# A change to a kernel

A Trainium2 kernel in Tile for eight cores. Each change is traced through the code before it is run; then its result is given, and at the end why.

## The inputs

From the reference program:

~~~python
kernel_name = 'mk_decoder_postln_d1_seqx_r8_105677'
~~~

The reference program's inputs, by name, type and shape, before any split over the cores:

~~~text
x: bfloat16 [32, 128, 128]
ctx_1024: bfloat16 [32, 128, 128]
L0_attn_wq: bfloat16 [16, 128, 8]
L0_attn_bq: bfloat16 [16, 1, 8]
L0_attn_wk: bfloat16 [16, 128, 8]
L0_attn_bk: bfloat16 [16, 1, 8]
L0_attn_wv: bfloat16 [16, 128, 8]
L0_attn_bv: bfloat16 [16, 1, 8]
L0_attn_wo: bfloat16 [128, 128]
L0_attn_bo: bfloat16 [128]
L0_xattn_Wk: bfloat16 [8, 8]
L0_xattn_Wq: bfloat16 [8, 8]
L0_xattn_Wv: bfloat16 [8, 8]
L0_xattn_Wo: bfloat16 [128, 128]
L0_ffn_W1: bfloat16 [512, 128]
L0_ffn_b1: bfloat16 [512]
L0_ffn_W2: bfloat16 [128, 512]
L0_ffn_b2: bfloat16 [128]
~~~

## The kernel

This version passes the check below.

~~~python
import numpy as np
import ml_dtypes
from concourse import mybir
import concourse.bass as bass
BF = mybir.dt.bfloat16
F32 = mybir.dt.float32
F16 = mybir.dt.float16
ACT = mybir.ActivationFunctionType
ALU = mybir.AluOpType
AX = mybir.AxisListType
SQ8 = float(1.0 / np.sqrt(8.0))
EPS = 1e-5
def input_shard_spec():
    s = ("core_a", "core_b", "hbm")
    return {"x": (s, None, None), "ctx_1024": (s, None, None)}
def _consts():
    p = np.arange(128)
    ident = np.eye(128, dtype=np.float32)
    blk = ((p[:, None] // 8) == (p[None, :] // 8)).astype(np.float32)
    mask4 = (((p[:, None] // 8) % 4) == np.arange(4)[None, :]).astype(np.float32)
    cb = np.concatenate([ident, blk], axis=1).astype(ml_dtypes.bfloat16)
    cf = np.concatenate([ident, mask4], axis=1).astype(np.float32)
    return cb, cf
def kernel(tc, ins, outs):
    nc = tc.nc
    x, ctx = ins["x"], ins["ctx_1024"]
    out = outs[0]
    cb_np, cf_np = _consts()
    cb_d = nc.inline_tensor(cb_np, name="cb_tab")
    cf_d = nc.inline_tensor(cf_np, name="cf_tab")
    from contextlib import ExitStack
    es = ExitStack()
    cst = es.enter_context(tc.sbuf_pool(name="cst", bufs=1))
    wk2 = es.enter_context(tc.sbuf_pool(name="wk2", bufs=2))
    wk4 = es.enter_context(tc.sbuf_pool(name="wk4", bufs=4))
    ps_s = es.enter_context(tc.psum_pool(name="ps_s", bufs=3))
    ps_m = es.enter_context(tc.psum_pool(name="ps_m", bufs=1))
    def T(shape, dt, name):
        return cst.tile(shape, dt, name=name)
    x_sb = T([128, 4, 128], BF, "x_sb")
    ctx_sb = T([128, 4, 128], BF, "ctx_sb")
    blk_sb = T([128, 128], BF, "blk_sb")
    idf_sb = T([128, 128], F32, "idf_sb")
    mask4 = T([128, 4], F32, "mask4")
    wq_sb = T([128, 16, 8], BF, "wq_sb")
    wk_sb = T([128, 16, 8], BF, "wk_sb")
    wv_sb = T([128, 16, 8], BF, "wv_sb")
    bv_sb = T([128, 128], BF, "bv_sb")
    wo_sb = T([128, 128], BF, "wo_sb")
    xwo_sb = T([128, 128], BF, "xwo_sb")
    xw8 = T([8, 3, 8], BF, "xw8")
    w1_sb = T([128, 4, 128], BF, "w1_sb")
    b1_sb = T([128, 4], BF, "b1_sb")
    w2_sb = T([128, 512], BF, "w2_sb")
    b2_sb = T([128, 128], BF, "b2_sb")
    rows = T([128, 3, 128], BF, "rows")
    E0 = T([128, 512], BF, "E0")
    idb_t = T([128, 128], BF, "idb")
    idb = idb_t[:]
    idf = idf_sb[:]
    blk = blk_sb[:]
    PE_, ACT_, DVE_, POOL_, SP_ = (mybir.EngineType.PE, mybir.EngineType.Activation, mybir.EngineType.DVE,
                                   mybir.EngineType.Pool, mybir.EngineType.SP)
    def psb(shape, dt, name):
        return ps_s.tile(shape, dt, name=name, tag="s")
    M = [ps_m.tile([128, 512], F32, name=f"M{i}") for i in range(2)]
    def bfv(i, lo, n):
        return M[i][:, lo:lo + n // 2].bitcast(BF)
    ms = tc.manual_schedule(engines={PE_, ACT_, DVE_, POOL_, SP_})
    ms.__enter__()
    xr = x[:, :, :].rearrange("b t d -> t b d")
    nc.sync.dma_start(x_sb[:, 0:1, :], xr[:, 0:1, :])
    nc.sync.dma_start(wq_sb[:], ins["L0_attn_wq"][:, :, :].rearrange("h d e -> d h e"))
    nc.sync.dma_start(wk_sb[:], ins["L0_attn_wk"][:, :, :].rearrange("h d e -> d h e"))
    nc.sync.dma_start(x_sb[:, 1:4, :], xr[:, 1:4, :])
    nc.sync.dma_start(wv_sb[:], ins["L0_attn_wv"][:, :, :].rearrange("h d e -> d h e"))
    nc.sync.dma_start(bv_sb[:], ins["L0_attn_bv"][:, :, :].rearrange("h o e -> (h o e)").partition_broadcast(128))
    nc.sync.dma_start(wo_sb[:], ins["L0_attn_wo"][:, :])
    nc.sync.dma_start(ctx_sb[:], ctx[:, :, :].rearrange("b t d -> t b d"))
    nc.sync.dma_start(xw8[:, 0, :], ins["L0_xattn_Wk"][:, :])
    nc.sync.dma_start(xw8[:, 1, :], ins["L0_xattn_Wq"][:, :])
    nc.sync.dma_start(xw8[:, 2, :], ins["L0_xattn_Wv"][:, :])
    nc.sync.dma_start(blk_sb[:], cb_d[:, 128:256])
    nc.sync.dma_start(xwo_sb[:], ins["L0_xattn_Wo"][:, :])
    nc.sync.dma_start(w1_sb[:], ins["L0_ffn_W1"][:, :].rearrange("(c p) d -> p c d", p=128))
    nc.sync.dma_start(w2_sb[:], ins["L0_ffn_W2"][:, :])
    nc.sync.dma_start(idf_sb[:], cf_d[:, 0:128])
    nc.sync.dma_start(b1_sb[:], ins["L0_ffn_b1"][:].rearrange("(c p) -> p c", p=128))
    nc.sync.dma_start(b2_sb[:], ins["L0_ffn_b2"][:].partition_broadcast(128))
    warm = T([128, 1], F32, "warm")
    nc.vector.memset(warm[:], 0.0)
    nc.vector.memset(E0[:], 0.0)
    nc.vector.memset(E0[0:1, :], 1.0)
    nc.vector.memset(rows[:], 0.0)
    wdump = T([128, 1], F32, "wdump")
    nc.scalar.activation(wdump[:], warm[:], ACT.Exp)
    nc.gpsimd.memset(idb, 0.0)
    nc.gpsimd.affine_select(out=idb, in_=idb, compare_op=ALU.not_equal, fill=1.0, base=0,
                            pattern=[[-1, 128]], channel_multiplier=1)
    nc.gpsimd.dma_start(mask4[:], cf_d[:, 128:132])
    for i, nm in enumerate(("L0_attn_bq", "L0_attn_bk")):
        nc.gpsimd.dma_start(rows[0:1, i, :], ins[nm][:, :, :].rearrange("h o e -> o (h e)"))
    nc.gpsimd.dma_start(rows[0:1, 2, :], ins["L0_attn_bo"][:].unsqueeze(0))
    nhalf = T([128, 4], F32, "nhalf")
    nc.gpsimd.memset(nhalf[:], -0.5)
    eps4 = T([128, 4], F32, "eps4")
    nc.gpsimd.memset(eps4[:], EPS)
    V9 = T([128, 4, 16, 9], BF, "V9")
    C9 = T([128, 4, 16, 9], BF, "C9")
    nc.gpsimd.memset(V9[:, :, :, 8:9], 1.0)
    nc.gpsimd.memset(C9[:, :, :, 8:9], 1.0)
    r255 = T([1, 128], F32, "r255")
    nc.gpsimd.memset(r255[:], 1.0 / 255.0)
    r127 = T([2, 128], F32, "r127")
    nc.gpsimd.memset(r127[:], 1.0 / 127.0)
    neg = T([128, 512], F16, "neg")
    nc.gpsimd.memset(neg[:], -1536.0)
    c1536 = T([128, 1], F32, "c1536")
    nc.gpsimd.memset(c1536[:], 1536.0)
    wq2 = wq_sb[:].rearrange("p h e -> p (h e)")
    wk2_ = wk_sb[:].rearrange("p h e -> p (h e)")
    wv2 = wv_sb[:].rearrange("p h e -> p (h e)")
    xT = T([128, 512], BF, "xT")
    Qm = T([128, 4, 512], BF, "Qm")
    QT = T([128, 384], BF, "QT")
    KT = T([128, 512], BF, "KT")
    woT = T([128, 128], BF, "woT")
    ua = psb([128, 2, 512], F32, "ua")
    ub = psb([128, 2, 512], F32, "ub")
    uc = psb([128, 2, 512], F32, "uc")
    nwarm = [0]
    def filler(t, n):
        for _ in range(n):
            nc.tensor.matmul(t, E0[:, 0:128], E0[:, :], start=True, stop=True)
    filler(uc[:, 0, :], 5)
    b0 = slice(0, 128)
    x0T_ps = bfv(0, 0, 128)
    nc.tensor.transpose(x0T_ps, x_sb[:, 0, :], idb)
    nc.vector.tensor_copy(xT[:, b0], x0T_ps)
    nc.tensor.matmul(ua[:, 0, b0], rows[:, 0, :], E0[:, b0], start=True, stop=False)
    nc.tensor.matmul(ua[:, 0, b0], wq2, xT[:, b0], start=False, stop=True)
    for j in range(2):
        nc.vector.tensor_scalar(Qm[:, j, b0], ua[:, 0, b0], mask4[:, j:j + 1], None, ALU.mult)
    for j in range(2, 4):
        nc.scalar.activation(Qm[:, j, b0], ua[:, 0, b0], ACT.Copy, scale=mask4[:, j:j + 1])
    nc.tensor.matmul(ua[:, 1, b0], rows[:, 1, :], E0[:, b0], start=True, stop=False)
    nc.tensor.matmul(ua[:, 1, b0], wk2_, xT[:, b0], start=False, stop=True)
    nc.vector.tensor_copy(KT[:, b0], ua[:, 1, b0])
    KKm = T([128, 4, 512], BF, "KKm")
    x1 = T([128, 4, 128], BF, "x1")
    x1T = T([128, 4, 128], BF, "x1T")
    x2 = T([128, 4, 128], F32, "x2")
    x2b = T([128, 4, 128], F32, "x2b")
    stat = T([128, 2, 4], F32, "stat")
    wo2T = T([128, 128], BF, "wo2T")
    PT, units, On, OT, Ysb, rd, mv, rs = {}, {}, {}, {}, {}, {}, {}, {}
    def S(k):
        n, u = k // 2, k % 2
        t = units[k] = psb([128, 2, 4, 128], F32, "sc")
        bs = slice(128 * (n % 4), 128 * (n % 4) + 128)
        if n < 4:
            for g in (2 * u, 2 * u + 1):
                r = slice(32 * g, 32 * g + 32)
                nc.tensor.matmul(t[:, g % 2], KT[r, bs], Qm[r, :, bs], start=True, stop=True, tile_position=(32 * g, 0))
        else:
            for j in range(4):
                for g in (2 * u, 2 * u + 1):
                    r = slice(32 * g, 32 * g + 32)
                    nc.tensor.matmul(t[:, g % 2, j, :], KKm[r, j, bs], x1T[r, n - 4, :], start=True, stop=True,
                                     tile_position=(32 * g, 0))
    def Ex(k):
        n, u = k // 2, k % 2
        if u == 0:
            PT[n] = wk2.tile([128, 2, 8, 128], BF, name="PT", tag="PT")
        nc.scalar.activation(PT[n][:, u].rearrange("p h q -> p (h q)"),
                             units[k][:].rearrange("p a h q -> p (a h q)"), ACT.Exp, scale=SQ8)
    def AV(n):
        Vn = V9 if n < 4 else C9
        for h in range(16):
            nc.tensor.matmul(M[n % 2][:, 9 * h:9 * h + 9], PT[n][:, h // 8, h % 8, :], Vn[:, n % 4, h, :],
                             start=True, stop=True)
    def onorm(n):
        O = M[n % 2][:, 0:144].rearrange("p (h e) -> p h e", e=9)
        rd[n] = wk2.tile([128, 16], F32, name="rd", tag="rd")
        nc.vector.reciprocal(rd[n][:], O[:, :, 8])
        On[n] = wk2.tile([128, 16, 8], BF, name="On", tag="On")
        nc.vector.tensor_tensor(On[n][:], O[:, :, 0:8], rd[n][:].unsqueeze(2).to_broadcast([128, 16, 8]), ALU.mult)
    def OTt(n):
        nc.tensor.transpose(bfv(n % 2, 144, 128), On[n][:].rearrange("p h e -> p (h e)"), idb)
    def OTc(n):
        OT[n] = wk2.tile([128, 128], BF, name="OT", tag="OT")
        nc.vector.tensor_copy(OT[n][:], bfv(n % 2, 144, 128))
    def WO(n):
        Y = M[n % 2][:, 208:336]
        if n < 4:
            nc.tensor.matmul(Y, E0[:, 0:128], rows[:, 2, :], start=True, stop=False)
            nc.tensor.matmul(Y, xT[:, 128 * n:128 * n + 128], idb, start=False, stop=False)
            nc.tensor.matmul(Y, OT[n][:], woT[:], start=False, stop=True)
        else:
            nc.tensor.matmul(Y, x1T[:, n - 4, :], idb, start=True, stop=False)
            nc.tensor.matmul(Y, OT[n][:], wo2T[:], start=False, stop=True)
    def bn(n):
        Y = M[n % 2][:, 208:336]
        st = wk2.tile([128, 6], F32, name="st", tag="st")
        nc.vector.bn_stats(st[:], Y)
        mv[n] = wk2.tile([128, 2], F32, name="mv", tag="mv")
        nc.vector.bn_aggr(mv[n][:], st[:])
        ve = wk2.tile([128, 1], F32, name="ve", tag="ve")
        nc.gpsimd.tensor_tensor(ve[:], mv[n][:, 1:2], eps4[:, 0:1], ALU.add)
        rs[n] = wk2.tile([128, 1], F32, name="rs", tag="rs")
        nc.gpsimd.tensor_tensor(rs[n][:], ve[:], nhalf[:, 0:1], ALU.pow)
    def ycopy(n):
        Ysb[n] = wk2.tile([128, 128], F32, name="Ysb", tag="Ysb")
        nc.vector.tensor_copy(Ysb[n][:], M[n % 2][:, 208:336])
    def lnorm(n):
        if n < 4:
            nc.vector.tensor_scalar(x1[:, n, :], Ysb[n][:], mv[n][:, 0:1], rs[n][:, 0:1], ALU.subtract, ALU.mult)
        else:
            b = n - 4
            nc.vector.tensor_scalar(x2[:, b, :], Ysb[n][:], mv[n][:, 0:1], rs[n][:, 0:1], ALU.subtract, ALU.mult)
            nc.vector.tensor_reduce(stat[:, 0, b:b + 1], x2[:, b, :], AX.X, ALU.max)
            nc.vector.tensor_reduce(stat[:, 1, b:b + 1], x2[:, b, :], AX.X, ALU.min, negate=True)
            nc.gpsimd.tensor_tensor(x2b[:, b, :], x2[:, b, :], b2_sb[:], ALU.add)
    def xTt(n):
        nc.tensor.transpose(bfv(n % 2, 336, 128), x1[:, n, :], idb)
    def xTc(n):
        nc.vector.tensor_copy(x1T[:, n, :], bfv(n % 2, 336, 128))
    def rest_qk():
        for b in range(1, 4):
            nc.tensor.transpose(ub[:, 0, 0:192].bitcast(BF)[:, 128 * (b - 1):128 * b], x_sb[:, b, :], idb)
        nc.vector.tensor_copy(xT[:, 128:512], ub[:, 0, 0:192].bitcast(BF))
        nc.tensor.matmul(uc[:, 0, 0:384], rows[:, 0, :], E0[:, 0:384], start=True, stop=False)
        nc.tensor.matmul(uc[:, 0, 0:384], wq2, xT[:, 128:512], start=False, stop=True)
        nc.tensor.matmul(uc[:, 1, 0:384], rows[:, 1, :], E0[:, 0:384], start=True, stop=False)
        nc.tensor.matmul(uc[:, 1, 0:384], wk2_, xT[:, 128:512], start=False, stop=True)
        nc.vector.tensor_copy(QT[:], uc[:, 0, 0:384])
        for j in range(4):
            nc.vector.tensor_scalar(Qm[:, j, 128:256], QT[:, 0:128], mask4[:, j:j + 1], None, ALU.mult)
        nc.vector.tensor_copy(KT[:, 128:512], uc[:, 1, 0:384])
        for j in range(4):
            nc.gpsimd.tensor_scalar(Qm[:, j, 256:512], QT[:, 128:384], mask4[:, j:j + 1], 0.0, ALU.mult, ALU.add)
    def v_side():
        for b in range(4):
            nc.tensor.matmul(M[1][:, 128 * b:128 * b + 128], xT[:, 128 * b:128 * b + 128], wv2, start=True, stop=True)
        bvb = bv_sb[:].rearrange("p (h e) -> p h e", e=8)
        for b in range(4):
            nc.vector.tensor_tensor(V9[:, b, :, 0:8], M[1][:, 128 * b:128 * b + 128].rearrange("p (h e) -> p h e", e=8),
                                    bvb, ALU.add)
    def wo_side():
        nc.tensor.transpose(bfv(0, 0, 128), wo_sb[:], idb)
        nc.vector.tensor_copy(woT[:], bfv(0, 0, 128))
    cT = T([128, 512], BF, "cT")
    w8 = T([8, 3, 16, 8], BF, "w8")
    id8 = T([8, 16, 8], BF, "id8")
    BDM = T([128, 128], BF, "BDM")
    BDv = T([128, 128], BF, "BDv")
    KKT = T([128, 512], BF, "KKT")
    xwoT = T([128, 128], BF, "xwoT")
    r2 = lambda ap: ap.rearrange("p h e -> p (h e)")
    bc = lambda ap, n: ap.unsqueeze(1).to_broadcast([8, n, 8])
    def c_side_pool():
        nc.gpsimd.tensor_copy(id8[:], bc(idb[0:8, 0:8], 16))
        for i in range(3):
            nc.gpsimd.tensor_copy(w8[:, i], bc(xw8[:, i, :], 16))
        for b in range(4):
            nc.gpsimd.tensor_copy(C9[:, b, :, 0:8], ctx_sb[:, b, :].rearrange("p (h e) -> p h e", e=8))
    def c_side1():
        for b in range(4):
            nc.tensor.transpose(bfv(1, 0, 512)[:, 128 * b:128 * b + 128], ctx_sb[:, b, :], idb)
        nc.vector.tensor_copy(cT[:], bfv(1, 0, 512))
        nc.tensor.matmul(M[1][:, 256:384], r2(w8[:, 0]), r2(w8[:, 1]), start=True, stop=True)
        nc.tensor.matmul(M[1][:, 384:512], r2(id8[:]), r2(w8[:, 2]), start=True, stop=True)
        nc.vector.tensor_tensor(BDM[:], M[1][:, 256:384], blk, ALU.mult)
        nc.vector.tensor_tensor(BDv[:], M[1][:, 384:512], blk, ALU.mult)
    def c_side2():
        nc.tensor.matmul(M[1][:], BDM[:], cT[:], start=True, stop=True)
        nc.vector.tensor_copy(KKT[:], M[1][:])
        for j in range(4):
            nc.gpsimd.tensor_scalar(KKm[:, j, 0:256], KKT[:, 0:256], mask4[:, j:j + 1], 0.0, ALU.mult, ALU.add)
    def c_side3():
        for j in range(4):
            nc.gpsimd.tensor_scalar(KKm[:, j, 256:512], KKT[:, 256:512], mask4[:, j:j + 1], 0.0, ALU.mult, ALU.add)
    def xwo_1():
        nc.tensor.transpose(bfv(0, 0, 128), xwo_sb[:], idb)
        nc.vector.tensor_copy(xwoT[:], bfv(0, 0, 128))
    def xwo_2():
        nc.tensor.matmul(M[0][:, 0:128], BDv[:], xwoT[:], start=True, stop=True)
        nc.vector.tensor_copy(wo2T[:], M[0][:, 0:128])
    wm = T([128, 2], F32, "wm")
    wmm = T([2, 1], F32, "wmm")
    wmd = T([2, 2], F32, "wmd")
    sw = T([128, 2], F32, "sw")
    isw = T([128, 2], F32, "isw")
    b1f = T([128, 4], F32, "b1f")
    wsrc = (w1_sb[:].rearrange("p c d -> p (c d)"), w2_sb[:])
    wqa = [T([128, 512], F16, f"wqa{i}") for i in range(2)]
    wqq = [T([128, 512], BF, f"wqq{i}") for i in range(2)]
    wqT = [T([128, 4, 128], BF, f"wqT{i}") for i in range(2)]
    def wq_max(i):
        nc.vector.tensor_reduce(wm[:, i:i + 1], wsrc[i], AX.X, ALU.max, apply_absolute_value=True)
    def wq_s1():
        nc.tensor.transpose(M[1][0:2, 384:512], wm[:], idf)
        nc.vector.tensor_reduce(wmm[:], M[1][0:2, 384:512], AX.X, ALU.max)
        nc.vector.tensor_scalar(wmd[:], idf[0:2, 0:2], wmm[:, 0:1], None, ALU.mult)
    def wq_s2():
        nc.tensor.matmul(M[0][:, 400:402], r127[:], wmd[:], start=True, stop=True)
        nc.vector.tensor_scalar(sw[:], M[0][:, 400:402], 1e-8, None, ALU.max)
        nc.vector.reciprocal(isw[:], sw[:])
    def wq_a(i):
        nc.gpsimd.tensor_scalar(wqa[i][:], wsrc[i], isw[:, i:i + 1], 1536.0, ALU.mult, ALU.add)
    def wq_b(i):
        nc.vector.tensor_scalar(wqa[i][:], wqa[i][:], 1536.0 + 127.0, 1536.0 - 127.0, ALU.min, ALU.max)
    def wq_c(i):
        nc.gpsimd.tensor_scalar(wqq[i][:], wqa[i][:], -1536.0, 1.0, ALU.add, ALU.mult)
    def wq_t(i):
        for c in range(4):
            nc.tensor.transpose(bfv(i, 0, 512)[:, 128 * c:128 * c + 128], wqq[i][:, 128 * c:128 * c + 128], idb)
        nc.vector.tensor_copy(wqT[i][:].rearrange("p c d -> p (c d)"), bfv(i, 0, 512))
    def b1cast():
        nc.vector.tensor_copy(b1f[:], b1_sb[:])
    side = {
        0: [v_side, wo_side],
        1: [c_side1, c_side2],
        2: [xwo_1, xwo_2, c_side3, b1cast],
        3: [lambda: wq_max(0)],
        4: [lambda: wq_max(1)],
        5: [wq_s1],
        6: [wq_s2, lambda: wq_a(0), lambda: wq_a(1)],
        7: [lambda: wq_b(0), lambda: wq_c(0)],
        8: [lambda: wq_b(1), lambda: wq_c(1)],
    }
    S(0)
    S(1)
    rest_qk()
    c_side_pool()
    for n in range(0, 11):
        if n < 8:
            Ex(2 * n)
            Ex(2 * n + 1)
        pa, pb, pc = n - 1, n - 2, n - 3
        if 0 <= pa < 8:
            AV(pa)
        if 0 <= pc < 4:
            xTt(pc)
        if 0 <= pb < 8:
            bn(pb)
        if 0 <= pc < 4:
            xTc(pc)
        if 0 <= pa < 8:
            onorm(pa)
        if 2 * n + 2 < 16:
            S(2 * n + 2)
            S(2 * n + 3)
        if 0 <= pb < 8:
            ycopy(pb)
        if 0 <= pa < 8:
            OTt(pa)
            OTc(pa)
            WO(pa)
        if 0 <= pb < 8:
            lnorm(pb)
        for f in side.get(n, ()):
            f()
    wq_t(0)
    wq_t(1)
    w1T, w2T = wqT
    ms.__exit__(None, None, None)
    def pm(shape, dt, name):
        return psb(shape, dt, name)
    x2T_ps = psb([128, 512], F32, "x2T_ps")
    for b in range(4):
        nc.tensor.transpose(x2T_ps[:, 128 * b:128 * b + 128], x2[:, b, :], idf)
    def allreduce_max(st2, k):
        t_ps = psb([1, 2, 128], F32, f"gt_ps{k}")
        for i in range(2):
            nc.tensor.transpose(t_ps[:, i, :], st2[:, i:i + 1], idf)
        mine = T([1, 2], F32, f"gmine{k}")
        nc.vector.tensor_reduce(mine[:], t_ps[:], AX.X, ALU.max)
        every = T([1, 8, 2], F32, f"gevery{k}")
        with tc.collective(replica_groups=[list(range(8))], shared_outs=[every[:]], sems=1) as cc:
            inc = cc.remote_dma_broadcast_einops(every[:], mine[:], remote_sem=cc.sems[0], repeat="R p f -> S p R f")
            cc.wait_inc(cc.sems[0], inc, acquire=[every[:]])
        g_ps = psb([128, 8, 2], F32, f"g_ps{k}")
        nc.tensor.matmul(g_ps[:].rearrange("p r s -> p (r s)"), r255[:], every[:].rearrange("p r s -> p (r s)"), start=True, stop=True)
        g = T([128, 2], F32, f"g{k}")
        nc.vector.tensor_reduce(g[:], g_ps[:].rearrange("p r s -> p s r"), AX.X, ALU.max)
        s = T([128, 1], F32, f"s{k}")
        nc.vector.tensor_scalar(s[:], g[:, 0:1], g[:, 1:2], 1e-8, ALU.add, ALU.max)
        inv = T([128, 1], F32, f"inv{k}")
        nc.vector.reciprocal(inv[:], s[:])
        z = T([128, 1], F32, f"z{k}")
        nc.vector.tensor_scalar(z[:], g[:, 1:2], inv[:, 0:1], 255.0, ALU.mult, ALU.mult)
        z2 = T([128, 1], F32, f"z2{k}")
        nc.vector.tensor_scalar(z2[:], z[:], 0.0, 255.0, ALU.max, ALU.min)
        z16 = T([128, 1], F16, f"z16{k}")
        nc.vector.tensor_scalar(z16[:], z2[:], 1536.0, None, ALU.add)
        lo = T([128, 2], F32, f"lo{k}")
        nc.vector.tensor_scalar(lo[:, 0:1], z16[:], -1.0, 3072.0, ALU.mult, ALU.add)
        nc.vector.tensor_scalar(lo[:, 1:2], z16[:], -1.0, 3072.0 + 255.0, ALU.mult, ALU.add)
        sx = T([128, 1], F32, f"sx{k}")
        nc.vector.tensor_scalar(sx[:], s[:], sw[:, k:k + 1], None, ALU.mult)
        return inv, lo, sx
    st1 = T([128, 2], F32, "st1")
    nc.vector.tensor_reduce(st1[:], stat[:], AX.X, ALU.max)
    inv, lo, sx = allreduce_max(st1, 0)
    xa = T([128, 512], F16, "xa")
    nc.scalar.activation(xa[:], x2T_ps[:], ACT.Identity, bias=c1536[:, 0:1], scale=inv[:, 0:1])
    xq = T([128, 512], F16, "xq")
    nc.vector.tensor_scalar(xq[:], xa[:], lo[:, 0:1], lo[:, 1:2], ALU.max, ALU.min)
    h = T([128, 4, 512], BF, "h")
    mx = T([128, 512], BF, "mx")
    mn = T([128, 512], BF, "mn")
    for c in range(4):
        if c % 2 == 0:
            hp = psb([128, 2, 512], F32, "h_ps")
        nc.tensor.matmul(hp[:, c % 2, :], w1T[:, c, :], neg[:], start=True, stop=False)
        nc.tensor.matmul(hp[:, c % 2, :], w1T[:, c, :], xq[:], start=False, stop=True)
        nc.scalar.activation(h[:, c, :], hp[:, c % 2, :], ACT.Gelu, bias=b1f[:, c:c + 1], scale=sx[:, 0:1])
        if c == 1:
            nc.vector.tensor_tensor(mx[:], h[:, 0, :], h[:, 1, :], ALU.max)
            nc.vector.tensor_tensor(mn[:], h[:, 0, :], h[:, 1, :], ALU.min)
        elif c > 1:
            nc.vector.tensor_tensor(mx[:], mx[:], h[:, c, :], ALU.max)
            nc.vector.tensor_tensor(mn[:], mn[:], h[:, c, :], ALU.min)
    st2 = T([128, 2], F32, "st2")
    nc.vector.tensor_reduce(st2[:, 0:1], mx[:], AX.X, ALU.max)
    nc.vector.tensor_reduce(st2[:, 1:2], mn[:], AX.X, ALU.min, negate=True)
    inv2, lo2, sx2 = allreduce_max(st2, 1)
    ha = T([128, 4, 512], F16, "ha")
    hq = T([128, 4, 512], F16, "hq")
    o_ps = pm([128, 4, 128], F32, "o_ps")
    for c in range(4):
        if c % 2 == 0:
            nc.vector.tensor_scalar(ha[:, c, :], h[:, c, :], inv2[:, 0:1], 1536.0, ALU.mult, ALU.add)
        else:
            nc.scalar.activation(ha[:, c, :], h[:, c, :], ACT.Identity, bias=c1536[:, 0:1], scale=inv2[:, 0:1])
        nc.vector.tensor_scalar(hq[:, c, :], ha[:, c, :], lo2[:, 0:1], lo2[:, 1:2], ALU.max, ALU.min)
    for t in range(4):
        for c in range(4):
            nc.tensor.matmul(o_ps[:, t, :], neg[:, 0:128], w2T[:, c, :], start=(c == 0), stop=False)
        for c in range(4):
            nc.tensor.matmul(o_ps[:, t, :], hq[:, c, 128 * t:128 * t + 128], w2T[:, c, :], start=False, stop=(c == 3))
    y = T([128, 4, 128], BF, "y")
    for t in range(4):
        pre = wk2.tile([128, 128], F32, name="pre", tag="pre")
        nc.vector.scalar_tensor_tensor(pre[:], o_ps[:, t, :], sx2[:, 0:1], x2b[:, t, :], ALU.mult, ALU.add)
        st = wk2.tile([128, 6], F32, name="st", tag="st")
        nc.vector.bn_stats(st[:], pre[:])
        mv = wk2.tile([128, 2], F32, name="mv", tag="mv")
        nc.vector.bn_aggr(mv[:], st[:])
        ve = wk2.tile([128, 1], F32, name="ve", tag="ve")
        nc.gpsimd.tensor_tensor(ve[:], mv[:, 1:2], eps4[:, 0:1], ALU.add)
        rs = wk2.tile([128, 1], F32, name="rs", tag="rs")
        nc.gpsimd.tensor_tensor(rs[:], ve[:], nhalf[:, 0:1], ALU.pow)
        nc.vector.tensor_scalar(y[:, t, :], pre[:], mv[:, 0:1], rs[:, 0:1], ALU.subtract, ALU.mult)
    ally = T([128, 8, 512], BF, "ally")
    with tc.collective(replica_groups=[list(range(8))], shared_outs=[ally[:]], sems=1) as cc:
        inc = cc.remote_dma_broadcast_einops(ally[:], y[:].rearrange("p t d -> p (t d)"), remote_sem=cc.sems[0], repeat="R p f -> S p R f")
        cc.wait_inc(cc.sems[0], inc, acquire=[ally[:]])
    nc.sync.dma_start(out[:, :, :].rearrange("rb t d -> t rb d"), ally[:].rearrange("p r (b d) -> p (r b) d", b=4))
    es.close()
~~~

## The check

Each version is built for the chip and then run in the instruction-level simulator with its race detector on. The run must end, and the outputs must be finite and agree with the reference within bounds. A version can fail by a data race, a semaphore race, a deadlock, NaN or inf, wrong values, a read of memory that it has not written, or a refusal by the build. The simulator fills memory that was never written with NaN and refuses most reads of bytes that still belong to an earlier tile. Tile gives a tile its slot at its first write; tiles of one tag take their slots in the order in which the code first writes them, while other ready work may be reordered; a deadlock over slots is found when the kernel is built.

## Change 1, to the kernel above

~~~diff
--- before.py
+++ after.py
@@ -53,7 +53,9 @@
     b1_sb = T([128, 4], BF, "b1_sb")
     w2_sb = T([128, 512], BF, "w2_sb")
     b2_sb = T([128, 128], BF, "b2_sb")
-    rows = T([128, 3, 128], BF, "rows")
+    rows = T([128, 2, 128], BF, "rows")
+    bo_sb = T([128, 128], BF, "bo_sb")
+    xb = T([128, 4, 128], F32, "xb")
     E0 = T([128, 512], BF, "E0")
     idb_t = T([128, 128], BF, "idb")
     idb = idb_t[:]
@@ -72,10 +74,13 @@
     nc.sync.dma_start(x_sb[:, 0:1, :], xr[:, 0:1, :])
     nc.sync.dma_start(wq_sb[:], ins["L0_attn_wq"][:, :, :].rearrange("h d e -> d h e"))
     nc.sync.dma_start(wk_sb[:], ins["L0_attn_wk"][:, :, :].rearrange("h d e -> d h e"))
+    for i, nm in enumerate(("L0_attn_bq", "L0_attn_bk")):
+        nc.sync.dma_start(rows[0:1, i, :], ins[nm][:, :, :].rearrange("h o e -> o (h e)"))
     nc.sync.dma_start(x_sb[:, 1:4, :], xr[:, 1:4, :])
     nc.sync.dma_start(wv_sb[:], ins["L0_attn_wv"][:, :, :].rearrange("h d e -> d h e"))
     nc.sync.dma_start(bv_sb[:], ins["L0_attn_bv"][:, :, :].rearrange("h o e -> (h o e)").partition_broadcast(128))
     nc.sync.dma_start(wo_sb[:], ins["L0_attn_wo"][:, :])
+    nc.sync.dma_start(bo_sb[:], ins["L0_attn_bo"][:].partition_broadcast(128))
     nc.sync.dma_start(ctx_sb[:], ctx[:, :, :].rearrange("b t d -> t b d"))
     nc.sync.dma_start(xw8[:, 0, :], ins["L0_xattn_Wk"][:, :])
     nc.sync.dma_start(xw8[:, 1, :], ins["L0_xattn_Wq"][:, :])
@@ -90,17 +95,13 @@
     warm = T([128, 1], F32, "warm")
     nc.vector.memset(warm[:], 0.0)
     nc.vector.memset(E0[:], 0.0)
-    nc.vector.memset(E0[0:1, :], 1.0)
     nc.vector.memset(rows[:], 0.0)
+    nc.vector.memset(E0[0:1, 0:384], 1.0)
     wdump = T([128, 1], F32, "wdump")
     nc.scalar.activation(wdump[:], warm[:], ACT.Exp)
     nc.gpsimd.memset(idb, 0.0)
     nc.gpsimd.affine_select(out=idb, in_=idb, compare_op=ALU.not_equal, fill=1.0, base=0,
                             pattern=[[-1, 128]], channel_multiplier=1)
-    nc.gpsimd.dma_start(mask4[:], cf_d[:, 128:132])
-    for i, nm in enumerate(("L0_attn_bq", "L0_attn_bk")):
-        nc.gpsimd.dma_start(rows[0:1, i, :], ins[nm][:, :, :].rearrange("h o e -> o (h e)"))
-    nc.gpsimd.dma_start(rows[0:1, 2, :], ins["L0_attn_bo"][:].unsqueeze(0))
     nhalf = T([128, 4], F32, "nhalf")
     nc.gpsimd.memset(nhalf[:], -0.5)
     eps4 = T([128, 4], F32, "eps4")
@@ -125,27 +126,32 @@
     QT = T([128, 384], BF, "QT")
     KT = T([128, 512], BF, "KT")
     woT = T([128, 128], BF, "woT")
-    ua = psb([128, 2, 512], F32, "ua")
-    ub = psb([128, 2, 512], F32, "ub")
+    ua = psb([128, 128], F32, "ua")
+    ub = psb([128, 128], F32, "ub")
     uc = psb([128, 2, 512], F32, "uc")
-    nwarm = [0]
-    def filler(t, n):
+    def filler(t, n, w=512):
         for _ in range(n):
-            nc.tensor.matmul(t, E0[:, 0:128], E0[:, :], start=True, stop=True)
+            nc.tensor.matmul(t[:, 0:w], E0[:, 384:512], E0[:, 0:w], start=True, stop=True)
     filler(uc[:, 0, :], 5)
     b0 = slice(0, 128)
-    x0T_ps = bfv(0, 0, 128)
-    nc.tensor.transpose(x0T_ps, x_sb[:, 0, :], idb)
-    nc.vector.tensor_copy(xT[:, b0], x0T_ps)
-    nc.tensor.matmul(ua[:, 0, b0], rows[:, 0, :], E0[:, b0], start=True, stop=False)
-    nc.tensor.matmul(ua[:, 0, b0], wq2, xT[:, b0], start=False, stop=True)
-    for j in range(2):
-        nc.vector.tensor_scalar(Qm[:, j, b0], ua[:, 0, b0], mask4[:, j:j + 1], None, ALU.mult)
-    for j in range(2, 4):
-        nc.scalar.activation(Qm[:, j, b0], ua[:, 0, b0], ACT.Copy, scale=mask4[:, j:j + 1])
-    nc.tensor.matmul(ua[:, 1, b0], rows[:, 1, :], E0[:, b0], start=True, stop=False)
-    nc.tensor.matmul(ua[:, 1, b0], wk2_, xT[:, b0], start=False, stop=True)
-    nc.vector.tensor_copy(KT[:, b0], ua[:, 1, b0])
+    b1 = slice(128, 256)
+    b13 = slice(128, 512)
+    nc.tensor.transpose(bfv(0, 0, 128), x_sb[:, 0, :], idb)
+    nc.vector.tensor_copy(xT[:, b0], bfv(0, 0, 128))
+    nc.vector.tensor_reduce(mask4[:], idb.rearrange("p (g j e) -> p j g e", g=4, j=4), AX.XY, ALU.add)
+    filler(uc[:, 0, :], 2)
+    nc.tensor.matmul(ua[:], wq2, xT[:, b0], start=True, stop=False)
+    nc.tensor.matmul(ua[:], rows[:, 0, :], E0[:, b0], start=False, stop=True)
+    nc.tensor.matmul(ub[:], wk2_, xT[:, b0], start=True, stop=False)
+    nc.tensor.matmul(ub[:], rows[:, 1, :], E0[:, b0], start=False, stop=True)
+    def qmask(o, src):
+        nc.vector.tensor_tensor(o, src.unsqueeze(1).to_broadcast([128, 4, 128]),
+                                mask4[:].unsqueeze(2).to_broadcast([128, 4, 128]), ALU.mult)
+    qmask(Qm[:, :, b0], ua[:])
+    nc.scalar.activation(KT[:, b0], ub[:], ACT.Copy)
+    for b in range(1, 4):
+        nc.tensor.transpose(bfv(1, 0, 384)[:, 128 * (b - 1):128 * b], x_sb[:, b, :], idb)
+    nc.vector.tensor_copy(xT[:, b13], bfv(1, 0, 384))
     KKm = T([128, 4, 512], BF, "KKm")
     x1 = T([128, 4, 128], BF, "x1")
     x1T = T([128, 4, 128], BF, "x1T")
@@ -191,61 +197,58 @@
         OT[n] = wk2.tile([128, 128], BF, name="OT", tag="OT")
         nc.vector.tensor_copy(OT[n][:], bfv(n % 2, 144, 128))
     def WO(n):
-        Y = M[n % 2][:, 208:336]
-        if n < 4:
-            nc.tensor.matmul(Y, E0[:, 0:128], rows[:, 2, :], start=True, stop=False)
-            nc.tensor.matmul(Y, xT[:, 128 * n:128 * n + 128], idb, start=False, stop=False)
-            nc.tensor.matmul(Y, OT[n][:], woT[:], start=False, stop=True)
-        else:
-            nc.tensor.matmul(Y, x1T[:, n - 4, :], idb, start=True, stop=False)
-            nc.tensor.matmul(Y, OT[n][:], wo2T[:], start=False, stop=True)
+        nc.tensor.matmul(M[n % 2][:, 208:336], OT[n][:], (woT if n < 4 else wo2T)[:], start=True, stop=True)
     def bn(n):
-        Y = M[n % 2][:, 208:336]
+        Ysb[n] = wk2.tile([128, 128], F32, name="Ysb", tag="Ysb")
+        resid = xb[:, n, :] if n < 4 else x1[:, n - 4, :]
+        nc.vector.tensor_tensor(Ysb[n][:], M[n % 2][:, 208:336], resid, ALU.add)
         st = wk2.tile([128, 6], F32, name="st", tag="st")
-        nc.vector.bn_stats(st[:], Y)
+        nc.vector.bn_stats(st[:], Ysb[n][:])
         mv[n] = wk2.tile([128, 2], F32, name="mv", tag="mv")
         nc.vector.bn_aggr(mv[n][:], st[:])
         ve = wk2.tile([128, 1], F32, name="ve", tag="ve")
         nc.gpsimd.tensor_tensor(ve[:], mv[n][:, 1:2], eps4[:, 0:1], ALU.add)
         rs[n] = wk2.tile([128, 1], F32, name="rs", tag="rs")
         nc.gpsimd.tensor_tensor(rs[n][:], ve[:], nhalf[:, 0:1], ALU.pow)
-    def ycopy(n):
-        Ysb[n] = wk2.tile([128, 128], F32, name="Ysb", tag="Ysb")
-        nc.vector.tensor_copy(Ysb[n][:], M[n % 2][:, 208:336])
-    def lnorm(n):
         if n < 4:
-            nc.vector.tensor_scalar(x1[:, n, :], Ysb[n][:], mv[n][:, 0:1], rs[n][:, 0:1], ALU.subtract, ALU.mult)
+            nc.gpsimd.tensor_scalar(x1[:, n, :], Ysb[n][:], mv[n][:, 0:1], rs[n][:, 0:1], ALU.subtract, ALU.mult)
         else:
             b = n - 4
-            nc.vector.tensor_scalar(x2[:, b, :], Ysb[n][:], mv[n][:, 0:1], rs[n][:, 0:1], ALU.subtract, ALU.mult)
-            nc.vector.tensor_reduce(stat[:, 0, b:b + 1], x2[:, b, :], AX.X, ALU.max)
-            nc.vector.tensor_reduce(stat[:, 1, b:b + 1], x2[:, b, :], AX.X, ALU.min, negate=True)
-            nc.gpsimd.tensor_tensor(x2b[:, b, :], x2[:, b, :], b2_sb[:], ALU.add)
+            mm = wk2.tile([128, 2], F32, name="mm", tag="mm")
+            nc.vector.tensor_reduce(mm[:, 0:1], Ysb[n][:], AX.X, ALU.max)
+            nc.vector.tensor_reduce(mm[:, 1:2], Ysb[n][:], AX.X, ALU.min)
+            mms[n] = mm
+    def stats2(n):
+        b = n - 4
+        mm = mms[n]
+        nc.vector.tensor_scalar(stat[:, :, b], mm[:], mv[n][:, 0:1], rs[n][:, 0:1], ALU.subtract, ALU.mult)
+        eng = nc.gpsimd if n < 7 else nc.vector
+        eng.tensor_scalar(x2[:, b, :], Ysb[n][:], mv[n][:, 0:1], rs[n][:, 0:1], ALU.subtract, ALU.mult)
+        nc.gpsimd.tensor_tensor(x2b[:, b, :], x2[:, b, :], b2_sb[:], ALU.add)
+    mms = {}
     def xTt(n):
         nc.tensor.transpose(bfv(n % 2, 336, 128), x1[:, n, :], idb)
     def xTc(n):
         nc.vector.tensor_copy(x1T[:, n, :], bfv(n % 2, 336, 128))
     def rest_qk():
-        for b in range(1, 4):
-            nc.tensor.transpose(ub[:, 0, 0:192].bitcast(BF)[:, 128 * (b - 1):128 * b], x_sb[:, b, :], idb)
-        nc.vector.tensor_copy(xT[:, 128:512], ub[:, 0, 0:192].bitcast(BF))
-        nc.tensor.matmul(uc[:, 0, 0:384], rows[:, 0, :], E0[:, 0:384], start=True, stop=False)
-        nc.tensor.matmul(uc[:, 0, 0:384], wq2, xT[:, 128:512], start=False, stop=True)
-        nc.tensor.matmul(uc[:, 1, 0:384], rows[:, 1, :], E0[:, 0:384], start=True, stop=False)
-        nc.tensor.matmul(uc[:, 1, 0:384], wk2_, xT[:, 128:512], start=False, stop=True)
-        nc.vector.tensor_copy(QT[:], uc[:, 0, 0:384])
+        nc.tensor.matmul(M[0][:, 0:384], wq2, xT[:, b13], start=True, stop=False)
+        nc.tensor.matmul(M[0][:, 0:384], rows[:, 0, :], E0[:, 0:384], start=False, stop=True)
+        nc.tensor.matmul(M[1][:, 0:384], wk2_, xT[:, b13], start=True, stop=False)
+        nc.tensor.matmul(M[1][:, 0:384], rows[:, 1, :], E0[:, 0:384], start=False, stop=True)
+        qmask(Qm[:, :, b1], M[0][:, 0:128])
+        nc.vector.tensor_copy(KT[:, b13], M[1][:, 0:384])
+    def q_side():
+        nc.vector.tensor_copy(QT[:, 0:256], M[0][:, 128:384])
         for j in range(4):
-            nc.vector.tensor_scalar(Qm[:, j, 128:256], QT[:, 0:128], mask4[:, j:j + 1], None, ALU.mult)
-        nc.vector.tensor_copy(KT[:, 128:512], uc[:, 1, 0:384])
-        for j in range(4):
-            nc.gpsimd.tensor_scalar(Qm[:, j, 256:512], QT[:, 128:384], mask4[:, j:j + 1], 0.0, ALU.mult, ALU.add)
-    def v_side():
+            nc.gpsimd.tensor_scalar(Qm[:, j, 256:512], QT[:, 0:256], mask4[:, j:j + 1], 0.0, ALU.mult, ALU.add)
+    def v_side_pe():
         for b in range(4):
             nc.tensor.matmul(M[1][:, 128 * b:128 * b + 128], xT[:, 128 * b:128 * b + 128], wv2, start=True, stop=True)
-        bvb = bv_sb[:].rearrange("p (h e) -> p h e", e=8)
+    def v_side():
+        bvb = bv_sb[:].rearrange("p (h e) -> p h e", e=8).unsqueeze(1)
         for b in range(4):
             nc.vector.tensor_tensor(V9[:, b, :, 0:8], M[1][:, 128 * b:128 * b + 128].rearrange("p (h e) -> p h e", e=8),
-                                    bvb, ALU.add)
+                                    bv_sb[:].rearrange("p (h e) -> p h e", e=8), ALU.add)
     def wo_side():
         nc.tensor.transpose(bfv(0, 0, 128), wo_sb[:], idb)
         nc.vector.tensor_copy(woT[:], bfv(0, 0, 128))
@@ -263,23 +266,25 @@
         for i in range(3):
             nc.gpsimd.tensor_copy(w8[:, i], bc(xw8[:, i, :], 16))
         for b in range(4):
+            nc.gpsimd.tensor_tensor(xb[:, b, :], x_sb[:, b, :], bo_sb[:], ALU.add)
+    def c9_pool():
+        for b in range(4):
             nc.gpsimd.tensor_copy(C9[:, b, :, 0:8], ctx_sb[:, b, :].rearrange("p (h e) -> p h e", e=8))
     def c_side1():
         for b in range(4):
             nc.tensor.transpose(bfv(1, 0, 512)[:, 128 * b:128 * b + 128], ctx_sb[:, b, :], idb)
-        nc.vector.tensor_copy(cT[:], bfv(1, 0, 512))
         nc.tensor.matmul(M[1][:, 256:384], r2(w8[:, 0]), r2(w8[:, 1]), start=True, stop=True)
         nc.tensor.matmul(M[1][:, 384:512], r2(id8[:]), r2(w8[:, 2]), start=True, stop=True)
+    def c_side1b():
+        nc.vector.tensor_copy(cT[:], bfv(1, 0, 512))
         nc.vector.tensor_tensor(BDM[:], M[1][:, 256:384], blk, ALU.mult)
         nc.vector.tensor_tensor(BDv[:], M[1][:, 384:512], blk, ALU.mult)
     def c_side2():
         nc.tensor.matmul(M[1][:], BDM[:], cT[:], start=True, stop=True)
+    def c_side2b():
         nc.vector.tensor_copy(KKT[:], M[1][:])
-        for j in range(4):
-            nc.gpsimd.tensor_scalar(KKm[:, j, 0:256], KKT[:, 0:256], mask4[:, j:j + 1], 0.0, ALU.mult, ALU.add)
-    def c_side3():
-        for j in range(4):
-            nc.gpsimd.tensor_scalar(KKm[:, j, 256:512], KKT[:, 256:512], mask4[:, j:j + 1], 0.0, ALU.mult, ALU.add)
+    def c_side3(j):
+        nc.vector.tensor_scalar(KKm[:, j, :], KKT[:], mask4[:, j:j + 1], None, ALU.mult)
     def xwo_1():
         nc.tensor.transpose(bfv(0, 0, 128), xwo_sb[:], idb)
         nc.vector.tensor_copy(xwoT[:], bfv(0, 0, 128))
@@ -318,16 +323,28 @@
         nc.vector.tensor_copy(wqT[i][:].rearrange("p c d -> p (c d)"), bfv(i, 0, 512))
     def b1cast():
         nc.vector.tensor_copy(b1f[:], b1_sb[:])
-    side = {
-        0: [v_side, wo_side],
-        1: [c_side1, c_side2],
-        2: [xwo_1, xwo_2, c_side3, b1cast],
+    def wqb_c(i):
+        wq_b(i)
+        wq_c(i)
+    mid_ = {
+        0: [v_side_pe, q_side, v_side, wo_side],
+        1: [c_side1, c_side1b],
+        2: [xwo_1],
+        3: [lambda: c_side3(2), lambda: c_side3(3)],
+        4: [],
+        5: [wq_s1],
+        6: [wq_s2],
+    }
+    end_ = {
+        0: [c9_pool],
+        1: [c_side2, c_side2b, lambda: c_side3(0), lambda: c_side3(1)],
+        2: [xwo_2, b1cast],
         3: [lambda: wq_max(0)],
         4: [lambda: wq_max(1)],
-        5: [wq_s1],
-        6: [wq_s2, lambda: wq_a(0), lambda: wq_a(1)],
-        7: [lambda: wq_b(0), lambda: wq_c(0)],
-        8: [lambda: wq_b(1), lambda: wq_c(1)],
+        5: [],
+        6: [lambda: wq_a(0), lambda: wq_a(1)],
+        7: [lambda: wqb_c(0)],
+        8: [lambda: wqb_c(1)],
     }
     S(0)
     S(1)
@@ -351,15 +368,15 @@
         if 2 * n + 2 < 16:
             S(2 * n + 2)
             S(2 * n + 3)
-        if 0 <= pb < 8:
-            ycopy(pb)
+        if 4 <= pb < 8:
+            stats2(pb)
+        for f in mid_.get(n, ()):
+            f()
         if 0 <= pa < 8:
             OTt(pa)
             OTc(pa)
             WO(pa)
-        if 0 <= pb < 8:
-            lnorm(pb)
-        for f in side.get(n, ()):
+        for f in end_.get(n, ()):
             f()
     wq_t(0)
     wq_t(1)
@@ -401,7 +418,8 @@
         nc.vector.tensor_scalar(sx[:], s[:], sw[:, k:k + 1], None, ALU.mult)
         return inv, lo, sx
     st1 = T([128, 2], F32, "st1")
-    nc.vector.tensor_reduce(st1[:], stat[:], AX.X, ALU.max)
+    nc.vector.tensor_reduce(st1[:, 0:1], stat[:, 0, :], AX.X, ALU.max)
+    nc.vector.tensor_reduce(st1[:, 1:2], stat[:, 1, :], AX.X, ALU.min, negate=True)
     inv, lo, sx = allreduce_max(st1, 0)
     xa = T([128, 512], F16, "xa")
     nc.scalar.activation(xa[:], x2T_ps[:], ACT.Identity, bias=c1536[:, 0:1], scale=inv[:, 0:1])
~~~

### Trace

1. The diff, in order.
 - `rows` shrinks to [128,2,128]; `bo_sb` [128,128] BF and `xb` [128,4,128] F32 are new.
 - The bq/bk DMAs into `rows[0:1, i, :]` move to the sync queue, above the memsets; a `bo_sb` broadcast load is added.
 - The E0 ones-row covers 0:384 only; the gpsimd loads of `mask4`, bq, bk and bo go.
 - `ua` and `ub` shrink under tag "s"; the filler takes E0[:,384:512] as weights; `mask4` comes from a reduce over `idb`; `qmask` is new; the KT block goes to ACT; blocks 1 to 3 are transposed in M[1].
 - `WO` becomes one matmul; `bn` adds the residual and, for n<4, writes x1 on gpsimd; `stats2`, `mms` and tag "mm" replace `ycopy` and `lnorm`.
 - `rest_qk` uses M[0] and M[1]; `q_side`, `v_side_pe`, `c9_pool`, `c_side1b` and `c_side2b` are split out; `c_side3(j)` writes KKm per j on DVE.
 - `side` becomes `mid_` (before OTt/OTc/WO) and `end_` (after them); the loop calls change accordingly.
 - `st1` becomes a max over stat[:,0,:] and a negated min over stat[:,1,:].

2. Do the bias rows survive? `nc.sync.dma_start(rows[0:1, i, :], ...)` now stands before `nc.vector.memset(rows[:], 0.0)`. Both write partition 0 of both rows. Dependencies follow code order, so the memset waits for the DMAs and then zeroes them. The matmuls `rows[:, 0, :]` with `E0[:, b0]` therefore add zero. bk shifts every key's score for a query equally and cancels in softmax, but bq does not. The printed lines do not show whether bq is zero or how large it is. This is a fault of value that shows only in the final comparison, if it exceeds the bounds.

3. E0: are ones still present where read? The bias matmuls use `E0[:, b0]` and `E0[:, 0:384]`, inside the ones range. The filler's weights at 384:512 were zeroed by the full memset. The old E0 use in `WO` is removed. All reads are of written bytes.

4. `mask4`: the view "p (g j e) -> p j g e" has g=4, j=4, e=8. Summing the last two axes at partition p gives 1 where j = (p//8)%4, equal to the old table. `idb` is filled by memset and affine_select earlier in code, and `qmask` reads mask4 afterwards. The output is F32. The `qmask` instruction has one PSUM input and one SBUF input, within the limit of one PSUM tensor that the Trainium skill's PSUM page states for VectorE. Closed.

5. Slots of tag "s": the largest tile is 2*512*4 = 4096 bytes, two banks; three slots take six banks, and M[0] and M[1] take the other two. First writes run uc, ua, ub, then S(0) and S(1). The uc tile ends with the second filler, ua with `qmask`, ub with the ACT copy; all precede S(0). No cycle over slots appears.

6. M in `rest_qk`: M[0][:,0:384] follows the copy of x0T, and M[1][:,0:384] follows the copy into `xT[:, b13]`. `q_side` reads M[0][:,128:384] at n=0 in `mid_`, before `wo_side` transposes into M[0]. `v_side_pe` overwrites M[1] after KT was copied. Tile orders these overlaps.

7. Residual and normalization: `xb` is written in `c_side_pool` before the loop and first read by bn(0) at n=2. bn(0) writes x1[:,0,:] at n=2, and xTt(0) reads it at n=3. Ysb, mv and rs for n=4 to 7 are made in bn and consumed by `stats2` in the same trip, so two buffers suffice. rs is positive, so normalizing the max and min of Ysb preserves their roles; `st1` negates the min once. GpSimd touches only SBUF here. Closed.

8. Side functions on M, trips 1 and 2. n=1: `c_side1` and `c_side1b` use M[1] while pa=0 uses M[0]; `c_side2` then fills M[1], which `c_side2b` copies to KKT. n=2: bn(0) reads M[0][:,208:336] before `xwo_1` writes M[0]; `xwo_2` comes after. Nothing live is overwritten.

9. KKm: who writes each j before the first read? Writers now:
 - n=1, `end_`: `c_side3(0), c_side3(1)` write KKm[:,0,:] and KKm[:,1,:].
 - n=3, `mid_`: `c_side3(2), c_side3(3)` write KKm[:,2,:] and KKm[:,3,:].
 Readers: `S(k)` with k//2 >= 4, through `KKm[r, j, bs]` for j in range(4). The loop calls `S(2 * n + 2)` when 2n+2 < 16. At n=0 that is S(2), S(3); at n=2, S(6), S(7), all in the n<4 branch using KT and Qm. At n=3 it is S(8), S(9): k//2 = 4, the KKm branch, with bs = 0:128.

10. Where does `mid_` stand relative to that call? The trip reads `S(2 * n + 2)`, `S(2 * n + 3)`, then `stats2`, then `for f in mid_.get(n, ())`. So at n=3, S(8) and S(9) are traced before `c_side3(2)` and `c_side3(3)`. Each does four j values times two g values, eight matmuls; those with j=2 and j=3 take as weights KKm[r,2,0:128] and KKm[r,3,0:128]. No earlier line writes them: the old pool code in `c_side2` and `c_side3` is gone, and KKm has no memset.

11. Could Tile wait for the later writer? Its dependency follows access history, so a write after a read makes the DVE write wait for PE; it does not move data backward. The engines are also inside `manual_schedule` over all five engines. KKm is in `cst` with one buffer under its own name, so the bytes are fresh, never written, and filled with NaN. x1T[:,0,:] is ready through xTc(0) at n=3, so only KKm is missing. At n=4, S(10) and S(11) find all four j written; the unwritten read is confined to batch 0 of the cross attention.

12. Ranking: the KKm read before any write occurs at n=3 on every schedule. Its NaN would enter the scores, Ex(8) and everything after, but the cause met first is the unwritten read. The zeroed `rows` matters only to final values and comes later. The forecast is a failure on the unwritten KKm[:,2:4], with NaN as the alternative name for the same event.

Verdict before the run: it reads memory that it has not written, or goes out of bounds (chance of passing: 3 in 100).

### Result

The version read memory that it had not written, or went out of bounds.

~~~text
concourse.bass_interp.WorkerFailure: Worker process crashed during simulation: 1 (exit code 1), 2 (exit code 1), 3 (exit code 1), 4 (exit code 1), 5 (exit code 1), 6 (exit code 1), 7 (exit code 1), 8 (exit code 1)
Worker 1 raised RuntimeError: Attempt to read data for sbuf tensor KKm_210 (id: 42) accessed memory that's uninitialized
(The other workers' errors are in this exception's `raised`, and on stderr.)
~~~

## Trying a fix

Steps 9 to 11 found it: KKm_210 is the tile `KKm`, whose j=2 and j=3 S(8) reads before `c_side3(2)` and `c_side3(3)`. Those writers belong in trip 2. The same slip, step 2's memset of `rows` placed after its loads, is mended too.

~~~diff
--- before.py
+++ after.py
@@ -75,4 +75,5 @@
     nc.sync.dma_start(wq_sb[:], ins["L0_attn_wq"][:, :, :].rearrange("h d e -> d h e"))
     nc.sync.dma_start(wk_sb[:], ins["L0_attn_wk"][:, :, :].rearrange("h d e -> d h e"))
+    nc.vector.memset(rows[:], 0.0)
     for i, nm in enumerate(("L0_attn_bq", "L0_attn_bk")):
         nc.sync.dma_start(rows[0:1, i, :], ins[nm][:, :, :].rearrange("h o e -> o (h e)"))
@@ -96,5 +97,4 @@
     nc.vector.memset(warm[:], 0.0)
     nc.vector.memset(E0[:], 0.0)
-    nc.vector.memset(rows[:], 0.0)
     nc.vector.memset(E0[0:1, 0:384], 1.0)
     wdump = T([128, 1], F32, "wdump")
@@ -331,5 +331,5 @@
         1: [c_side1, c_side1b],
         2: [xwo_1],
-        3: [lambda: c_side3(2), lambda: c_side3(3)],
+        3: [],
         4: [],
         5: [wq_s1],
@@ -339,5 +339,5 @@
         0: [c9_pool],
         1: [c_side2, c_side2b, lambda: c_side3(0), lambda: c_side3(1)],
-        2: [xwo_2, b1cast],
+        2: [xwo_2, b1cast, lambda: c_side3(2), lambda: c_side3(3)],
         3: [lambda: wq_max(0)],
         4: [lambda: wq_max(1)],
~~~

All four parts of `KKm` are written by the end of trip 2, from `KKT` filled in trip 1, before S(8). The loads of `rows` now wait for its memset, so the biases survive. No tile or slot is added. Later trips never ran: `stats2`, the negated minimum in `st1` and the new residual could hide a second fault, but their recounted order and values hold. Chance of passing: 88 in 100.

The patched version passed the check.

The pass confirms the move of `c_side3(2), c_side3(3)` to trip 2 as a cure: data now precedes the read. The `rows` hunks were not tested alone, so the run does not prove them needed. No order beyond need is added; given up are the change's place for two DVE products in trip 3 and its loads of `rows` that waited for no memset. `mid_` of trip 2, after `xwo_1`, would serve too. The patched version was not run on a chip.

## Why change 1 failed

The deciding rule, that unwritten memory may as a rule not be read, comes from the check. In the first kernel, `c_side2` and `c_side3` wrote all four j by the end of n=2. The second fault falls under the rule that overlapping writes keep code order: there, the memset of `rows` stood before its loads.

A chip would be harmed as well: by the code, the matmuls would take whatever bytes SBUF held as weights for batch 0 of the cross attention.

The trace in hindsight. Steps 9 to 11 decided it, and they hold. The choice in step 12 between NaN and an unwritten read is settled for the read.

Step 2's second fault stands in the failing code. The patched version lacks it, with `nc.vector.memset(rows[:], 0.0)` ahead of the loads. Whether the zeroed bq alone would exceed the bounds was not run.

To carry over. When the filling of one tile is split by index and spread over loop trips, list the trip and the place within the trip of each index's write, and compare it with the first reader of that index; a reader that loops over all indices needs every one of them.
